# A change to a kernel

A Trainium2 kernel in Tile. Each change is traced through the code before it is run; then its result is given, and at the end why.

## The inputs

From the reference program:

~~~python
kernel_name = 'mk_decoder_preln_d1_seqx_r4_af1ab0'
~~~

The reference program's inputs, by name, type and shape:

~~~text
x: float32 [2, 512, 1024]
ctx_4096: float32 [2, 1024, 1024]
L0_attn_w_qkv: float32 [1536, 1024]
L0_attn_b_qkv: float32 [1536]
L0_attn_w_o: float32 [1024, 1024]
L0_attn_b_o: float32 [1024]
L0_xattn_x1_scale: float32 [1]
L0_xattn_x1_zp: float32 [1]
L0_xattn_x2_scale: float32 [1]
L0_xattn_x2_zp: float32 [1]
L0_ffn_W_org: float32 [1024, 1024]
L0_ffn_lora_down: float32 [8, 1024, 64]
L0_ffn_lora_up: float32 [8, 64, 1024]
L0_ffn_lora_keys: float32 [8, 128]
L0_ffn_Wq: float32 [128, 1024]
~~~

## The kernel

This version passes the check below.

~~~python
import math
from contextlib import ExitStack
import concourse.bass as bass
import concourse.tile as tile
from concourse import mybir
from concourse.masks import make_identity
from concourse._compat import with_exitstack
F32 = mybir.dt.float32
BF16 = mybir.dt.bfloat16
AF = mybir.ActivationFunctionType
ALU = mybir.AluOpType
AX = mybir.AxisListType
P = 128
B, S, D = 2, 512, 1024
NH, NKV, HD = 32, 8, 32
CTX = 1024
E, R = 8, 64
KD = 128
NT = S // P
NK = D // P
NC = NH * HD // P
KV = NKV * HD
EPS = 1e-5
QMIN, QMAX = 0.0, 255.0
ROUND = 1.5 * 2.0**23
MASKED = -1e20
BIG = 3.0e38
HALF = 128.0
IN_ORDER = {
    getattr(mybir.EngineType, n) for n in ('PE', 'DVE', 'Activation', 'Pool')
}
NS = 3
QUERIES = ((3,), (2,), (1, 0))
KEYS = ((0,), (1,), (2, 3))
SLOT_S = (3.4, 2.9, 3.8)
SLOT_T = (0.8, 1.6, 0.8)
SIDE = (3.4, 3.8, 3.2)
FILL_1 = 123.0
FILL_2 = 90.0
@with_exitstack
def kernel_body(
    ctx: ExitStack,
    tc: tile.TileContext,
    x: bass.AP,
    cx: bass.AP,
    wqT: bass.AP,
    wkvT: bass.AP,
    bqk: bass.AP,
    bv: bass.AP,
    woT: bass.AP,
    bo: bass.AP,
    qp: bass.AP,
    worgT: bass.AP,
    down: bass.AP,
    up: bass.AP,
    keysT: bass.AP,
    wqfT: bass.AP,
    cos: bass.AP,
    sin: bass.AP,
    out: bass.AP,
):
    nc = tc.nc
    ctx.enter_context(tc.manual_schedule(engines=IN_ORDER))
    stack = ctx.enter_context(ExitStack())
    pool = lambda name, bufs, on=stack, **kw: on.enter_context(tc.tile_pool(name=name, bufs=bufs, **kw))
    PSUM = bass.MemoryType.PSUM
    const = pool("const", 1)
    ring = pool("ring", 1)
    act = pool("act", 3)
    xres = pool("xres", 1)
    xnp = pool("xn", 2)
    small = pool("small", 2)
    ps_mm = pool("ps_mm", 3, space=PSUM)
    attn = ExitStack()
    kvp = pool("kv", 2, attn)
    qtp = pool("qt", 8, attn)
    rope = pool("rope", 1, attn)
    ptp = pool("pt", 1, attn)
    msp = pool("ms", 3, attn)
    rows = pool("rows", 2, attn)
    ps_sc = pool("ps_sc", 1, attn, space=PSUM)
    ps_pv = pool("ps_pv", 1, attn, space=PSUM)
    def constant(shape, name, dtype=F32):
        return const.tile(shape, dtype, tag=name, name=name)
    def load_x(dst, i):
        nc.sync.dma_start(dst, x[i * P : (i + 1) * P, :])
    xt = [xres.tile([P, D], F32, tag=f"x{t}", name=f"x0_{t}") for t in range(NT)]
    load_x(xt[0], 0)
    ident = constant([P, P], "ident")
    make_identity(nc, ident)
    identb = constant([P, P], "identb", BF16)
    nc.vector.tensor_copy(identb, ident)
    ones = constant([P, P], "ones")
    nc.gpsimd.memset(ones, 1.0)
    onesb = constant([P, P], "onesb", BF16)
    nc.gpsimd.memset(onesb, 1.0)
    power = constant([P, 1], "power")
    nc.gpsimd.memset(power, -0.5)
    mask = constant([P, S], "mask", BF16)
    nc.gpsimd.memset(mask, 0.0)
    nc.gpsimd.affine_select(
        out=mask[:, S - P :],
        in_=mask[:, S - P :],
        compare_op=ALU.is_ge,
        fill=MASKED,
        base=0,
        pattern=[[-1, P]],
        channel_multiplier=1,
    )
    spread = constant([P, P], "spread", BF16)
    nc.gpsimd.memset(spread, 1.0)
    for sign, base in ((1, -3), (-1, 5)):
        nc.gpsimd.affine_select(
            out=spread,
            in_=spread,
            compare_op=ALU.is_ge,
            fill=0.0,
            base=base,
            pattern=[[-32 * sign, 4], [0, 32]],
            channel_multiplier=sign,
        )
    terms = []
    for i in range(2):
        m = constant([P, NT, 4, 32], f"terms{i}", BF16)
        nc.gpsimd.memset(m, 0.0)
        terms.append(m)
    def load_tiles(src, name, cols, per, width, where):
        rows = src.shape[0]
        tiles = []
        for j in range(rows // P // per):
            w = where([P, per, width], f"{name}{j}")
            nc.sync.dma_start(
                w, src[j * per * P : (j + 1) * per * P, cols].rearrange("(c p) n -> p c n", p=P)
            )
            tiles.append(w)
        return lambda k: tiles[k // per][:, k % per, :]
    def load_rows(src, name, where):
        n = src.shape[1]
        return load_tiles(src, name, slice(0, n), 1024 // n, n, where)
    def ring_a(shape, name, dtype=F32):
        return ring.tile(shape, dtype, tag="a", bufs=4, name=name)
    def ring_b(shape, name, dtype=F32):
        return ring.tile(shape, dtype, tag="b", bufs=8, name=name)
    mm_pools = [ps_mm] * 3
    mm_count = [0]
    def mm(shape, name, dtype=F32):
        mm_count[0] += 1
        return mm_pools[mm_count[0] % len(mm_pools)].tile(shape, dtype, tag="mm", name=name)
    turn = [0]
    xn_done = []
    def evacuate(dst, src):
        turn[0] += 1
        if turn[0] % 2 or not xn_done or free[0]:
            nc.scalar.copy(dst, src)
        else:
            nc.vector.tensor_copy(dst, src)
    def moments(src, name):
        st = small.tile([P, 2, 6], F32, tag="bnst", name=f"st_{name}")
        for h in range(2):
            nc.vector.bn_stats(st[:, h, :], src[:, h * 512 : (h + 1) * 512])
        mv = small.tile([P, 2], F32, tag="mv", name=f"mv_{name}")
        nc.vector.bn_aggr(mv, st.rearrange("p a b -> p (a b)"))
        rstd = small.tile([P, 1], F32, tag="rstd", name=f"rstd_{name}")
        nc.vector.tensor_scalar(rstd, mv[:, 1:2], EPS, None, ALU.add)
        nc.gpsimd.tensor_tensor(rstd, rstd, power, ALU.pow)
        return mv[:, 0:1], rstd
    def normal(dst, src, mean, rstd):
        nc.vector.tensor_scalar(dst, src, mean, rstd, ALU.subtract, ALU.mult)
    def transpose_f32(dst, t, src, name):
        for g in range(NK // 4):
            ps = mm([P, 4, P], f"tr_{name}_{g}")
            for j in range(4):
                k = 4 * g + j
                nc.tensor.transpose(ps[:, j, :], src[:, k * P : (k + 1) * P], ident)
                yield 0.11
            evacuate(dst[:, 4 * g : 4 * g + 4, t * P : (t + 1) * P], ps)
    now = [0.0]
    done = {}
    def finish(key):
        done[key] = now[0]
    def ready(key, us):
        return key in done and now[0] >= done[key] + us
    queue = []
    credit = [0.0]
    at = [0.0]
    def step():
        key, gen = queue[0]
        try:
            us = next(gen)
            if us is None:
                return False
            credit[0] -= us
            now[0] += us
        except StopIteration:
            queue.pop(0)
            if key[0] != "q" and key[0] != "k":
                finish(key)
        return True
    def may_start():
        key = queue[0][0]
        if key == "post":
            return at[0] >= NC + 1.5
        return key[0] != "q" or key[1] <= at[0] + NC - 2.25
    def fill(us):
        credit[0] += us
        while queue and credit[0] > 0 and may_start():
            if not step():
                credit[0] = min(credit[0], 3.0)
                break
    def need(key):
        while key not in done:
            if any(k == key for k, _ in queue):
                step()
            else:
                side_piece()
    soon, side = [], []
    spare = [0.0]
    free = [False]
    def piece(us, fn, key=None, where=side, apart=False):
        where.append((us, fn, key, apart))
        if free[0]:
            side_piece()
    def side_piece():
        us, fn, key, _ = (soon or side).pop(0)
        fn()
        spare[0] -= us
        if key:
            finish(key)
    def side_work(us):
        spare[0] = min(spare[0], 1.0) + us
        begun = False
        while soon or (side and not (begun and side[0][3])):
            if spare[0] <= 0:
                break
            begun = begun or not soon
            side_piece()
    def force(key):
        while key not in done:
            side_piece()
    swap = [i ^ 1 for i in range(32)]
    xT, kTs, vs, qTs, wo = {}, {}, {}, {}, []
    def rotate(dst, ps, bias_col, key):
        name = "_".join(map(str, key))
        bias = bqk_sb[:, bias_col : bias_col + 1]
        bias_swapped = bsw_sb[:, bias_col : bias_col + 1]
        def first():
            sh = rope.tile([P, S], F32, tag="sh", name=f"sh_{name}")
            nc.vector.stream_shuffle(sh, ps, swap)
            nc.vector.scalar_tensor_tensor(sh, sh, bias_swapped, sin_sb, ALU.add, ALU.mult)
            def second():
                nc.vector.scalar_tensor_tensor(dst, ps, bias, cos_sb, ALU.add, ALU.mult)
                nc.vector.tensor_tensor(dst, dst, sh, ALU.add)
            soon.insert(0, (1.5, second, key, False))
        piece(1.5, first, None, soon)
    def g_project(dst, b, w, bias_col, key):
        ps = mm([P, S], "pj_" + "_".join(map(str, key)))
        for k in range(NK):
            nc.tensor.matmul(ps, w(k), xT[b][:, k, :], start=(k == 0), stop=(k == NK - 1))
            yield 0.86
        rotate(dst, ps, bias_col, key)
    def g_k(b, c):
        if b not in kTs:
            kTs[b] = kvp.tile([P, 2, S], F32, tag="kT", name=f"kT{b}")
        yield from g_project(kTs[b][:, c, :], b, wk[c], NC + c, ("k", b, c))
    def g_q(b, c):
        qTs[b, c] = qtp.tile([P, S], F32, tag="qT", name=f"qT{b}_{c}")
        yield from g_project(qTs[b, c], b, wq[c], c, ("q", b * NC + c))
        if b == B - 1:
            wo_k = ring_b([P, D], f"wo{c}")
            nc.sync.dma_start(wo_k, woT[c * P : (c + 1) * P, :])
            wo.append(wo_k)
    def g_v(b, tiles=range(NT)):
        if b not in vs:
            vs[b] = kvp.tile([P, NT, KV], F32, tag="v", name=f"v{b}")
        for t in tiles:
            ps = mm([P, KV], f"v_{b}_{t}")
            for k in range(NK):
                nc.tensor.matmul(
                    ps, xT[b][:, k, t * P : (t + 1) * P], wv(k), start=(k == 0), stop=(k == NK - 1)
                )
                yield 0.43
            nc.vector.tensor_tensor(vs[b][:, t, :], ps, bv_sb, ALU.add)
    wv = load_tiles(wkvT, "wv", slice(KV, 2 * KV), 4, KV, ring_a)
    for t in range(1, NT):
        load_x(xt[t], t)
    bv_sb = constant([P, KV], "bv_sb")
    nc.sync.dma_start(bv_sb, bv.broadcast_to([P, KV]))
    wk = [load_tiles(wkvT, f"wk{c}_", slice(c * P, (c + 1) * P), NK, P, ring_a) for c in range(2)]
    bqk_sb = constant([P, NC + 2], "bqk_sb")
    nc.sync.dma_start(bqk_sb, bqk)
    cos_sb = constant([P, S], "cos_sb")
    nc.sync.dma_start(cos_sb, cos)
    sin_sb = constant([P, S], "sin_sb")
    nc.sync.dma_start(sin_sb, sin)
    wq = [load_tiles(wqT, f"wq{c}_", slice(c * P, (c + 1) * P), NK, P, ring_b) for c in range(2)]
    x1_raw = act.tile([P, NT, D], F32, tag="act", name="x1_raw")
    for t in range(NT):
        load_x(x1_raw[:, t, :], NT + t)
    wq += [load_tiles(wqT, f"wq{c}_", slice(c * P, (c + 1) * P), NK, P, ring_b) for c in range(2, NC)]
    qp_sb = constant([P, 4], "qp_sb")
    nc.sync.dma_start(qp_sb, qp.broadcast_to([P, 4]))
    keys_sb = constant([P, E], "keys_sb")
    nc.sync.dma_start(keys_sb, keysT)
    def load_bo(name):
        t = xnp.tile([P, D], F32, tag="xn", name=name)
        nc.scalar.dma_start(t, bo.broadcast_to([P, D]))
        return t
    def run(gen):
        for _ in gen:
            pass
    xT[0] = act.tile([P, NK, S], F32, tag="act", name="xT0")
    xn0 = []
    def norm_x0(t):
        xn0.append(xnp.tile([P, D], F32, tag="xn", name=f"xn_a{t}"))
        normal(xn0[t], xt[t], *moments(xt[t], f"a{t}"))
    norm_x0(0)
    norm_x0(1)
    for t in range(NT):
        run(transpose_f32(xT[0], t, xn0[t], f"a{t}"))
        if t + 2 < NT:
            norm_x0(t + 2)
        run(g_v(0, [t]))
    xn_done.append(True)
    bsw_sb = constant([P, NC + 2], "bsw_sb")
    nc.vector.stream_shuffle(bsw_sb, bqk_sb, swap)
    bo_sb = load_bo("bo0")
    def norm_x1(t):
        mean, rstd = moments(x1_raw[:, t, :], f"a{NT + t}")
        normal(x1_raw[:, t, :], x1_raw[:, t, :], mean, rstd)
    norm_x1(0)
    norm_x1(1)
    for c in range(2):
        run(g_k(0, c))
        need(("k", 0, c))
        norm_x1(2 + c)
    run(g_q(0, 0))
    need(("q", 0))
    def add_bo(xi, bo_sb):
        nc.vector.tensor_tensor(xi, xi, bo_sb, ALU.add)
    for t in range(NT):
        piece(1.4, lambda t=t: add_bo(xt[t], bo_sb))
    inv_s = constant([P, 2], "inv_s")
    nc.vector.reciprocal(inv_s[:, 0:1], qp_sb[:, 0:1])
    nc.vector.reciprocal(inv_s[:, 1:2], qp_sb[:, 2:3])
    z_off = constant([P, 2], "z_off")
    for w in range(2):
        nc.vector.tensor_scalar(
            z_off[:, w : w + 1], qp_sb[:, 2 * w + 1 : 2 * w + 2], -1.0, HALF, ALU.mult, ALU.add
        )
    s12 = constant([P, 1], "s12")
    nc.vector.tensor_tensor(s12, qp_sb[:, 0:1], qp_sb[:, 2:3], ALU.mult)
    zs = constant([P, 2], "zs")
    nc.vector.tensor_scalar(zs, z_off, s12, None, ALU.mult)
    zz = constant([P, 1], "zz")
    nc.vector.tensor_scalar(zz, z_off[:, 0:1], zs[:, 1:2], float(CTX), ALU.mult, ALU.mult)
    def g_x1():
        xT[1] = act.tile([P, NK, S], F32, tag="act", name="xT1")
        for t in range(NT):
            yield from transpose_f32(xT[1], t, x1_raw[:, t, :], f"a{NT + t}")
    scale = 1.0 / math.sqrt(HD)
    stats, mT, invs, pts, pvs, oT = {}, {}, {}, {}, {}, {}
    def row(s):
        return slice(32 * s, 32 * s + 32)
    def scores(g, j):
        b, c = divmod(g, NC)
        if g not in stats:
            stats[g] = small.tile([P, NT, 4, 2], F32, tag="stats", name=f"stats{g}")
        sc = ps_sc.tile([P, 4, S], F32, tag="sc", name=f"sc{g}_{j}")
        parts = []
        at_col = 0
        for t in QUERIES[j]:
            klen = (t + 1) * P
            part = slice(at_col, at_col + klen)
            at_col += klen
            parts.append((t, klen, part))
            for s in range(4):
                nc.tensor.matmul(
                    sc[:, s, part],
                    qTs[b, c][row(s), t * P : (t + 1) * P],
                    kTs[b][row(s), c // 4, :klen],
                    start=True,
                    stop=True,
                )
        now[0] += 0.2 + 0.86 * at_col / S
        for s in range(4):
            for t, klen, part in parts:
                ms = msp.tile([P, S], F32, tag="ms", name=f"ms{g}_{t}_{s}")
                least = stats[g][:, t, s, 0:1]
                nc.vector.tensor_tensor_reduce(
                    out=ms[:, :klen],
                    in0=sc[:, s, part],
                    in1=mask[:, S - klen :],
                    scale=-scale,
                    scalar=BIG,
                    op0=ALU.add,
                    op1=ALU.min,
                    accum_out=least,
                )
                nc.scalar.activation(
                    ms[:, :klen],
                    ms[:, :klen],
                    AF.Exp,
                    bias=least,
                    scale=-1.0,
                    accum_out=stats[g][:, t, s, 1:2],
                )
    def split(g):
        st = stats.pop(g)
        nc.vector.reciprocal(st[:, :, :, 1], st[:, :, :, 1])
        nc.gpsimd.tensor_scalar(st[:, :, :, 0], st[:, :, :, 0], 1.0 / scale, None, ALU.mult)
        term = terms[g % 2][:, :, :, 0:6].rearrange("p t s (w i) -> p t s w i", i=3)
        nc.gpsimd.tensor_copy(term[..., 0], st)
        nc.gpsimd.tensor_tensor(st, st, term[..., 0], ALU.subtract)
        nc.gpsimd.tensor_copy(term[..., 1], st)
        nc.gpsimd.tensor_tensor(term[..., 2], st, term[..., 1], ALU.subtract)
    def turn_terms(g):
        ps = mm([P, NT, P], f"tm{g}", BF16)
        for t in range(NT):
            nc.tensor.transpose(
                ps[:, t, :], terms[g % 2][:, t, :, :].rearrange("p a b -> p (a b)"), identb
            )
        mT[g] = rows.tile([P, S], BF16, tag="mT", name=f"mT{g}")
        nc.scalar.copy(mT[g], ps.rearrange("p a b -> p (a b)"))
    def spread_sums(g):
        invs[g] = mm([P, S], f"inv{g}")
        nc.tensor.matmul(invs[g], spread, mT[g], start=True, stop=True)
    def keep_sums(g):
        inv_sb = rows.tile([P, S], F32, tag="inv", name=f"inv_sb{g}")
        nc.scalar.copy(inv_sb, invs[g])
        invs[g] = inv_sb
    def weights(g, j):
        b, c = divmod(g, NC)
        sc = ps_sc.tile([P, 4, S], F32, tag="sc", name=f"st{g}_{j}")
        parts = []
        n = 0
        for kb in KEYS[j]:
            parts.append((kb, slice(n, n + S - kb * P)))
            n += S - kb * P
        for kb, part in parts:
            for s in range(4):
                nc.tensor.matmul(
                    sc[:, s, part],
                    kTs[b][row(s), c // 4, kb * P : (kb + 1) * P],
                    qTs[b, c][row(s), kb * P :],
                    start=True,
                    stop=False,
                )
            for s in range(4):
                nc.tensor.matmul(
                    sc[:, s, part],
                    onesb[32 * s : 32 * s + 3, :],
                    mT[g][32 * s : 32 * s + 3, kb * P :],
                    start=False,
                    stop=True,
                )
        now[0] += 0.2 + 1.1 * n / S
        pt = ptp.tile([P, 4, n], F32, tag=f"pt{j}", name=f"pt{g}_{j}")
        nc.scalar.activation(pt, sc[:, :, :n], AF.Exp, scale=scale)
        for kb, part in parts:
            diagonal = pt[:, :, part.start : part.start + P]
            nc.gpsimd.affine_select(
                out=diagonal,
                in_=diagonal,
                compare_op=ALU.is_ge,
                fill=0.0,
                base=0,
                pattern=[[0, 4], [1, P]],
                channel_multiplier=-1,
            )
        pts[g, j] = pt, parts
    def attend(g, j):
        b, c = divmod(g, NC)
        if j == 0:
            pvs[g] = ps_pv.tile([P, S], F32, tag="pv", name=f"pv{g}")
        pt, parts = pts.pop((g, j))
        for kb, part in parts:
            for s in range(4):
                h = 4 * (c // 4) + s
                nc.tensor.matmul(
                    pvs[g][row(s), kb * P :],
                    vs[b][:, kb, h * HD : (h + 1) * HD],
                    pt[:, s, part],
                    start=(kb == 0),
                    stop=(kb == NT - 1),
                )
        now[0] += 0.3 + 0.86 * parts[-1][1].stop / S
        if j == NS - 1:
            if c == 0:
                oT[b] = act.tile([P, NC, S], F32, tag="act", name=f"oT{b}")
            nc.vector.tensor_tensor(oT[b][:, c, :], pvs.pop(g), invs.pop(g), ALU.mult)
    q1T, x3T, q2, corr, xs, hs = {}, {}, {}, {}, {}, {}
    row_sum = {}
    def load_ctx(b, bufs, dst, where=None):
        width = bufs[0].shape[-1]
        parts = [(k, c) for k in range(CTX // P) for c in range(0, D, width)]
        n = len(parts)
        def load(i):
            if i < n:
                k, c = parts[i]
                nc.sync.dma_start(bufs[i % len(bufs)], cx[b][k * P : (k + 1) * P, c : c + width])
        def scaled(i):
            r = bufs[i % len(bufs)]
            nc.scalar.activation(r, r, AF.Identity, bias=qp_sb[:, 3:4], scale=inv_s[:, 1:2])
        def rounded(i):
            k, c = parts[i]
            if c == 0:
                q2[b, k] = dst(k)
            r = bufs[i % len(bufs)]
            nc.vector.tensor_scalar(r, r, QMIN, QMAX, ALU.max, ALU.min)
            nc.vector.tensor_scalar(
                q2[b, k][:, c : c + width], r, ROUND, ROUND + HALF, ALU.add, ALU.subtract
            )
        def begin():
            for i in range(len(bufs)):
                load(i)
        if where is not None:
            begin()
            for i in range(n):
                where.append(lambda i=i: (scaled(i), rounded(i), load(i + len(bufs))))
        else:
            piece(0.1, begin)
            piece(0.1, lambda: None, None, side, True)
            for i in range(n):
                piece(0.3, lambda i=i: scaled(i), None, side, True)
                piece(1.5, lambda i=i: (rounded(i), load(i + len(bufs))), None, side, True)
    def g_columns(b):
        corr[b] = const.tile([P, D], F32, tag="corr", name=f"corr{b}")
        for h in range(2):
            cols = slice(h * 512, (h + 1) * 512)
            ps = mm([P, 512], f"cs{b}_{h}")
            for k in range(CTX // P):
                nc.tensor.matmul(
                    ps, onesb, q2[b, k][:, cols], start=(k == 0), stop=(k == CTX // P - 1)
                )
                yield 0.22
            nc.scalar.activation(corr[b][:, cols], ps, AF.Identity, scale=zs[:, 0:1])
    def g_tokens(b, t, h, terms_, name, how):
        cols = slice(h * 512, (h + 1) * 512)
        ps = mm([P, 512], f"{name}{b}_{t}_{h}")
        for k, (l, r) in enumerate(terms_):
            nc.tensor.matmul(
                ps, l[:, t * P : (t + 1) * P], r[:, cols], start=(k == 0), stop=(k == len(terms_) - 1)
            )
            yield 0.22 if how == "ctx" else 0.86
        xh = xs[b][t][:, cols]
        if how == "ctx":
            nc.vector.scalar_tensor_tensor(xh, ps, s12, xh, ALU.mult, ALU.add)
        else:
            nc.vector.tensor_tensor(xh, xh, ps, ALU.add)
    a1, corrections = {}, {}
    def quantize_rows(b, t):
        name = f"b{b}_{t}"
        xi = xs[b][t]
        got = {}
        def begin():
            got["m"] = moments(xi, name)
        def scaled():
            mean, rstd = got["m"]
            nc.vector.tensor_scalar(rstd, rstd, inv_s[:, 0:1], None, ALU.mult)
            off = small.tile([P, 1], F32, tag="off", name=f"off_{name}")
            nc.vector.scalar_tensor_tensor(off, mean, rstd, qp_sb[:, 1:2], ALU.mult, ALU.subtract)
            got["x"] = xnp.tile([P, D], F32, tag="xn", name=f"xn_{name}")
            nc.vector.tensor_scalar(got["x"], xi, rstd, off, ALU.mult, ALU.subtract)
        def rounded():
            xn = got["x"]
            nc.vector.tensor_scalar(xn, xn, QMIN, QMAX, ALU.max, ALU.min)
            a = small.tile([P, D], BF16, tag="a1", name=f"a1_{name}")
            nc.vector.tensor_scalar(a, xn, ROUND, ROUND + HALF, ALU.add, ALU.subtract)
            a1[b, t] = a
            got["t"] = small.tile([P, 1], F32, tag="total", bufs=NT, name=f"total_{name}")
            nc.scalar.activation(xn, a, AF.Copy, accum_out=got["t"])
        def corrected():
            total = got["t"]
            nc.vector.tensor_scalar(total, total, zs[:, 1:2], zz, ALU.mult, ALU.add)
            nc.vector.scalar_tensor_tensor(xi, xi, total, corr[b], ALU.add, ALU.add)
        piece(1.9, begin)
        piece(1.5, scaled, None, side, True)
        piece(1.5, rounded, ("a1", b, t))
        corrections[b, t] = corrected
    def g_turn_a(b, t):
        force(("a1", b, t))
        if not q1T:
            both = act.tile([P, B, NK, S], BF16, tag="act", name="q1T")
            for i in range(B):
                q1T[i] = both[:, i, :, :]
        ps = mm([P, NK, P], f"ta{b}_{t}", BF16)
        for k in range(NK):
            nc.tensor.transpose(ps[:, k, :], a1[b, t][:, k * P : (k + 1) * P], identb)
            yield 0.06
        evacuate(q1T[b][:, :, t * P : (t + 1) * P], ps)
    x3 = {}
    x3p = [xnp]
    def norm_rows(b, t):
        got = {}
        def begin():
            got["m"] = moments(xs[b][t], f"c{b}_{t}")
        def end():
            x3[b, t] = x3p[0].tile([P, D], F32, tag="xn", name=f"xn_c{b}_{t}")
            normal(x3[b, t], xs[b][t], *got["m"])
        piece(1.9, begin)
        piece(1.0, end, ("x3", b, t), side, True)
    xsums = {}
    def g_turn_x(b, t):
        force(("x3", b, t))
        if b not in x3T:
            x3T[b] = act.tile([P, NK, S], F32, tag="act", name=f"x3T{b}")
            xsums[b] = small.tile([P, NT, NK], F32, tag="xsums", name=f"xsums{b}")
        yield from transpose_f32(x3T[b], t, x3.pop((b, t)), f"c{b}_{t}")
        nc.vector.tensor_reduce(
            xsums[b][:, t, :], x3T[b][:, :, t * P : (t + 1) * P], AX.X, ALU.add
        )
    coefs = {}
    NE = E * R // P
    kscale = 1.0 / (S * math.sqrt(KD))
    def g_route(b, wqf):
        xsum = small.tile([P, NK], F32, tag="xsum", name=f"xsum{b}")
        nc.vector.tensor_reduce(xsum, xsums[b].rearrange("p t k -> p k t"), AX.X, ALU.add)
        psq = mm([P, 1], f"psq{b}")
        for k in range(NK):
            nc.tensor.matmul(
                psq, wqf(k), xsum[:, k : k + 1], start=(k == 0), stop=(k == NK - 1)
            )
            yield 0.25
        qcol = small.tile([P, 1], F32, tag="qcol", name=f"qcol{b}")
        nc.vector.tensor_copy(qcol, psq)
        qrep = small.tile([P, P], F32, tag="a1", name=f"qrep{b}")
        nc.vector.tensor_scalar(qrep, ones, qcol, None, ALU.mult)
        coefs[b] = qrep
    def g_route2(b):
        pss = mm([P, E], f"pss{b}")
        nc.tensor.matmul(pss, coefs[b], keys_sb, start=True, stop=True)
        yield 0.3
        rmax = small.tile([P, 1], F32, tag="rmax", name=f"rmax{b}")
        nc.vector.tensor_reduce(rmax, pss, AX.X, ALU.max)
        nc.vector.tensor_scalar(rmax, rmax, -kscale, None, ALU.mult)
        ex = small.tile([P, E], F32, tag="ex", name=f"ex{b}")
        rden = small.tile([P, 1], F32, tag="rden", name=f"rden{b}")
        nc.scalar.activation(ex, pss, AF.Exp, bias=rmax, scale=kscale, accum_out=rden)
        nc.vector.reciprocal(rden, rden)
        coef = small.tile([P, NE], F32, tag="coef", name=f"coef{b}")
        pairs = ex.rearrange("p (j e) -> p j e", e=2)
        for e in range(2):
            half = slice(e * R, (e + 1) * R)
            nc.vector.tensor_scalar(
                coef[half, :], pairs[half, :, e], rden[half, :], None, ALU.mult
            )
        coefs[b] = coef
    tail = {}
    def g_hidden(b, j, wdown):
        if j % 2 == 0:
            hs[b, j // 2] = tail["hs"]([P, 2, S], f"hs{b}_{j // 2}")
        ps = mm([P, S], f"h{b}_{j}")
        for k in range(NK):
            nc.tensor.matmul(
                ps,
                wdown(k)[:, j * P : (j + 1) * P],
                x3T[b][:, k, :],
                start=(k == 0),
                stop=(k == NK - 1),
            )
            yield 0.86
        nc.scalar.activation(hs[b, j // 2][:, j % 2, :], ps, AF.Copy, scale=coefs[b][:, j : j + 1])
    units = []
    w = {}
    late = []
    def unit(key, deps, fn):
        units.append((key, deps, fn))
    def load(key, deps, fn):
        def run():
            w[key[0]] = fn()
            return iter(())
        unit(key, deps, run)
    tiles = range(NT)
    def all_of(name, b):
        return [((name, b, t, h), 0.0) for t in tiles for h in range(2)]
    def W(b, t, h):
        yield from g_tokens(b, t, h, [(oT[b][:, k, :], wo[k]) for k in range(NC)], "wo", "")
        if h:
            quantize_rows(b, t)
    def C(b, t):
        corrections.pop((b, t))()
        spare[0] -= 1.6
        for h in range(2):
            yield from g_tokens(
                b, t, h, [(q1T[b][:, k, :], q2[b, k]) for k in range(NK)], "ct", "ctx"
            )
        norm_rows(b, t)
    def base(b, t, h):
        yield from g_tokens(b, t, h, [(x3T[b][:, k, :], w["org"](k)) for k in range(NK)], "wb", "")
    def up_and_out(b, t, h):
        terms_ = [(hs[b, j // 2][:, j % 2, :], w["up"](j)) for j in range(NE)]
        yield from g_tokens(b, t, h, terms_, "up", "")
        if h:
            i = b * NT + t
            nc.sync.dma_start(out[i * P : (i + 1) * P, :], xs[b][t])
    def chain_units(b, turn_us, ct_us, x_us):
        unit(("cs", b), [(("q2", b), 3.0)], lambda: g_columns(b))
        for t in tiles:
            unit(("A", b, t), [(("a1", b, t), turn_us)], lambda t=t: g_turn_a(b, t))
            unit(
                ("C", b, t),
                [(("A", b, t), ct_us), (("cs", b), 1.5)],
                lambda t=t: C(b, t),
            )
            unit(("X", b, t), [(("x3", b, t), x_us)] + all_of("W", b), lambda t=t: g_turn_x(b, t))
    def w_units(b):
        for t in tiles:
            for h in range(2):
                unit(("W", b, t, h), [], lambda t=t, h=h: W(b, t, h))
    def g_post():
        while units:
            for i, (key, deps, fn) in enumerate(units):
                if all(ready(*d) for d in deps):
                    break
            else:
                if not free[0]:
                    yield None
                    continue
                i = min(
                    range(len(units)),
                    key=lambda i: sum(d[0] not in done for d in units[i][1]),
                )
                key, deps, fn = units[i]
                for d, _ in deps:
                    force(d)
            units.pop(i)
            yield from fn()
            finish(key)
            if free[0] and late:
                late.pop(0)()
    def q_work(i):
        return (("q", i), g_q(i // NC, i % NC))
    queue += [q_work(1), q_work(2), ("x1", g_x1()), q_work(3), ("v1", g_v(1)), (("k", 1, 0), g_k(1, 0))]
    queue += [q_work(i) for i in range(4, B * NC - 2)]
    queue += [(("k", 1, 1), g_k(1, 1))] + [q_work(i) for i in range(B * NC - 2, B * NC)]
    q2_tiles = {}
    def into(b):
        def dst(k):
            if k % 2 == 0:
                q2_tiles[b, k // 2] = (ring_a if b == 0 else tail["q2"])(
                    [P, 2, D], f"q2_{b}_{k // 2}", BF16
                )
            return q2_tiles[b, k // 2][:, k % 2, :]
        return dst
    fill(3.0)
    spare[0] = credit[0] = 0.0
    last = B * NC
    slots = sum(SLOT_S) + sum(SLOT_T)
    rate = FILL_1 / (NC * slots + SLOT_S[0] + SLOT_T[0] + SLOT_S[1] + SLOT_T[1])
    for g in range(last + 1):
        for j in range(NS):
            at[0] = g + j / NS
            if g == NC + 1 and j == 2:
                rate = FILL_2 / ((NC - 1) * slots + SLOT_S[2] + SLOT_T[2])
            if g < last:
                if j == 0:
                    need(("q", g))
                    if g == NC:
                        need(("k", 1, 0))
                    if g == NC + NC // 2:
                        need(("k", 1, 1))
                scores(g, j)
            fill(rate * SLOT_S[j])
            if j == 1 and g:
                spread_sums(g - 1)
            now_kb = (g - 2, NS - 1) if j == 0 else (g - 1, j - 1)
            last_kb = (g - 2, j + 1) if j < 2 else (g - 1, 0)
            if now_kb[0] >= 0:
                weights(*now_kb)
            if last_kb[0] >= 0:
                attend(*last_kb)
            if j == 1 and g:
                keep_sums(g - 1)
            side_work(SIDE[j])
            if j == 0 and g:
                turn_terms(g - 1)
            fill(rate * SLOT_T[j])
        if g < last:
            split(g)
        if g == 2:
            raws = [xnp.tile([P, D], F32, tag="xn", name=f"ctx_raw{i}") for i in range(2)]
            load_ctx(0, raws, into(0))
            piece(0.1, lambda: None, ("q2", 0))
        if g == NC - 1:
            xs[0] = xt
            chain_units(0, 2.0, 1.5, 2.0)
            w_units(0)
            queue.append(("post", g_post()))
    weights(last - 1, NS - 1)
    attend(last - 1, NS - 2)
    attend(last - 1, NS - 1)
    while soon or side:
        side_piece()
    attn.close()
    free[0] = True
    tailp = pool("tail", 1)
    ps_tail = pool("ps_tail", 5, space=PSUM)
    mm_pools[:] = [ps_mm, ps_tail, ps_tail, ps_mm, ps_tail, ps_tail, ps_mm, ps_tail]
    x3p[0] = pool("tail_x3", 2)
    def in_tail(tag, bufs):
        return lambda shape, name, dtype=F32: tailp.tile(shape, dtype, tag=tag, bufs=bufs, name=name)
    tail["q2"] = in_tail("q2", 4)
    tail["hs"] = in_tail("hs", 4)
    tail_x = in_tail("x1", 4)
    raw_tile = in_tail("raw", 4)
    qf_tile = in_tail("qf", 1)
    xs[1] = []
    bo_sb = load_bo("bo1")
    for t in range(NT):
        xi = tail_x([P, D], f"x1_{t}")
        load_x(xi, NT + t)
        xs[1].append(xi)
    raws = [raw_tile([P, S], f"raw{i}") for i in range(4)]
    for t in range(NT):
        late.append(lambda t=t: add_bo(xs[1][t], bo_sb))
    late.pop(0)()
    load_ctx(1, raws, into(1), late)
    late.append(lambda: finish(("q2", 1)))
    rest = units[:]
    units.clear()
    chain_units(1, 5.0, 3.0, 5.0)
    units.extend(rest)
    w_units(1)
    load(("org",), all_of("W", 1), lambda: load_rows(worgT, "worg", ring_b))
    load(("qf",), all_of("W", 1), lambda: load_rows(wqfT, "wqf", qf_tile))
    load(("down",), [(("C", 0, t), 0.0) for t in tiles], lambda: load_rows(down, "down", ring_a))
    for b in range(B):
        for t in tiles:
            for h in range(2):
                unit(
                    ("B", b, t, h),
                    [(("X", b, t), 4.0), (("org",), 0.0)],
                    lambda b=b, t=t, h=h: base(b, t, h),
                )
    for b in range(B):
        all_x = [(("X", b, t), 4.0) for t in tiles]
        unit(("R1", b), all_x + [(("qf",), 8.0)], lambda b=b: g_route(b, w["qf"]))
        unit(("R2", b), [(("R1", b), 4.0)], lambda b=b: g_route2(b))
    all_b = all_of("B", 0) + all_of("B", 1)
    load(("up",), all_b, lambda: load_rows(up, "up", ring_b))
    for b in range(B):
        for j in range(NE):
            unit(
                ("H", b, j),
                [(("R2", b), 0.0), (("down",), 0.0)],
                lambda b=b, j=j: g_hidden(b, j, w["down"]),
            )
    for b in range(B):
        for t in tiles:
            for h in range(2):
                unit(
                    ("U", b, t, h),
                    [(("H", b, NE - 1), 2.0), (("up",), 0.0)],
                    lambda b=b, t=t, h=h: up_and_out(b, t, h),
                )
    queue.append(("post", g_post()))
    while queue:
        step()
    for fn in late:
        fn()
_OUTS = [((B * S, D), "float32")]
def _layout(i):
    import numpy as np
    f32 = np.float32
    w, bias = np.asarray(i["L0_attn_w_qkv"]), np.asarray(i["L0_attn_b_qkv"])
    heads = [4 * (4 * (c // 4) + s) + c % 4 for c in range(NC) for s in range(4)]
    perm = np.concatenate([np.arange(h * HD, (h + 1) * HD) for h in heads])
    qd = NH * HD
    inv_freq = 1.0 / np.power(f32(10000.0), np.arange(0, HD, 2, dtype=f32) / f32(HD))
    ang = np.arange(S, dtype=f32)[None, :] * inv_freq.astype(f32)[:, None]
    cos = np.tile(np.repeat(np.cos(ang), 2, axis=0), (P // HD, 1))
    sign = np.tile(np.array([-1.0, 1.0], f32), P // 2)[:, None]
    sin = np.tile(np.repeat(np.sin(ang), 2, axis=0), (P // HD, 1)) * sign
    qk_bias = np.concatenate([bias[:qd][perm], bias[qd : qd + KV]])
    given = {
        "x": np.asarray(i["x"]).reshape(B * S, D),
        "ctx": np.asarray(i["ctx_4096"]),
        "wqT": w[:qd][perm].T,
        "wkvT": w[qd:].T,
        "bqk": qk_bias.reshape(NC + 2, P).T,
        "bv": bias[qd + KV :].reshape(1, KV),
        "woT": np.asarray(i["L0_attn_w_o"]).T[perm],
        "bo": np.asarray(i["L0_attn_b_o"]).reshape(1, D),
        "qp": np.concatenate(
            [np.asarray(i[f"L0_xattn_{n}"]).reshape(1) for n in ("x1_scale", "x1_zp", "x2_scale", "x2_zp")]
        ).reshape(1, 4),
        "worgT": np.asarray(i["L0_ffn_W_org"]).T,
        "down": np.asarray(i["L0_ffn_lora_down"]).transpose(1, 0, 2).reshape(D, E * R),
        "up": np.asarray(i["L0_ffn_lora_up"]).reshape(E * R, D),
        "keysT": np.asarray(i["L0_ffn_lora_keys"]).T,
        "wqfT": np.asarray(i["L0_ffn_Wq"]).T,
        "cos": cos.astype(f32),
        "sin": sin.astype(f32),
    }
    return {f"in_{n}_dram": np.ascontiguousarray(a) for n, a in given.items()}
def kernel(**inputs):
    import numpy as _np
    import concourse.bacc as _bacc
    import concourse.tile as _tile
    from concourse import mybir as _mybir
    from concourse.bass_utils import run_bass_kernel_spmd as _run
    nc = _bacc.Bacc("TRN2", target_bir_lowering=False, num_devices=1)
    arrays = _layout(inputs)
    args = []
    for name, a in arrays.items():
        args.append(nc.dram_tensor(name, a.shape, _mybir.dt.from_np(a.dtype), kind="ExternalInput").ap())
    for i, (shape, dtype) in enumerate(_OUTS):
        dt = _mybir.dt.from_np(_np.dtype(dtype))
        args.append(nc.dram_tensor(f"out_{i}_dram", shape, dt, kind="ExternalOutput").ap())
    with _tile.TileContext(nc) as tc:
        kernel_body(tc, *args)
    r = _run(nc, [arrays], core_ids=[0])
    return r.results[0]["out_0_dram"].reshape(B, S, D)
~~~

## The check

Each version is built for the chip and then run in the instruction-level simulator with its race detector on. The run must end, and the outputs must be finite and agree with the reference within bounds. A version can fail by a data race, a semaphore race, a deadlock, NaN or inf, wrong values, a read of memory that it has not written, or a refusal by the build. The simulator fills memory that was never written with NaN and refuses most reads of bytes that still belong to an earlier tile. Tile gives a tile its slot at its first write; tiles of one tag take their slots in the order in which the code first writes them, while other ready work may be reordered; a deadlock over slots is found when the kernel is built.

## Change 1, to the kernel above

~~~diff
--- before.py
+++ after.py
@@ -35,8 +35,8 @@
 SLOT_S = (3.4, 2.9, 3.8)
 SLOT_T = (0.8, 1.6, 0.8)
 SIDE = (3.4, 3.8, 3.2)
-FILL_1 = 123.0
-FILL_2 = 90.0
+FILL_1 = 113.0
+FILL_2 = 80.0
 @with_exitstack
 def kernel_body(
     ctx: ExitStack,
@@ -731,8 +731,8 @@
     def q_work(i):
         return (("q", i), g_q(i // NC, i % NC))
     queue += [q_work(1), q_work(2), ("x1", g_x1()), q_work(3), ("v1", g_v(1)), (("k", 1, 0), g_k(1, 0))]
-    queue += [q_work(i) for i in range(4, B * NC - 2)]
-    queue += [(("k", 1, 1), g_k(1, 1))] + [q_work(i) for i in range(B * NC - 2, B * NC)]
+    queue += [q_work(i) for i in range(4, NC + 1)]
+    queue += [(("k", 1, 1), g_k(1, 1))] + [q_work(i) for i in range(NC + 1, B * NC)]
     q2_tiles = {}
     def into(b):
         def dst(k):
~~~

### Trace

1. Hunk 1: `FILL_1` 123→113 and `FILL_2` 90→80. These scale `rate`, so they move only the program position of queued PE work. Hunk 2: `("k", 1, 1)` moves from behind q13 to behind q8 (NC = 8, B*NC = 16). The set q4..q15 is kept: `range(4, 9)` then `range(9, 16)`. Places touched by position: tag "a" of `ring` (4 slots), tag "b" (8), `qt` (8), `act` (3), `xn` (2), `mm`.

2. Numbers. One slot group is 10.1 + 3.2 = 13.3, and the divisor is 106.4 + 8.7 = 115.1. `rate` goes from 1.069 to 0.982, about 13.06 us per g against 14.2. A projection is 8 × 0.86 = 6.88, x1 3.52, v1 13.76. After the first `fill(3.0)`, 3.44 of q1 remains.
Cumulative ends: x1 13.84, v1 34.5, k10 41.4, q8 75.8, k11 82.6, q15 130.8.

3. Does k11 have its inputs at the new place? It reads `wk[1]`, loaded in the prologue, and `xT[1]`, made by `g_x1`, still ahead of it. `kTs[1]` exists because `("k", 1, 0)` remains earlier. Its reader, with `c // 4 == 1`, starts at g = 12, behind `need(("k", 1, 1))`. Closed.

4. Tag "a" holds wv0, wv1, wk0, wk1, and then the four `q2_0_*` tiles. The fourth, k = 6, takes wk1's slot, so a DVE write emitted before k11 could block in-order DVE. The ctx pieces are queued at the end of g = 2. `side[0][3]` allows one apart piece per `side_work` once begun, three calls per g: begin, marker and scaled0 in g = 3; then r0 s1 r1, s2 r2 s3, r3 s4 r4, s5 r5 s6; r6 at g = 8, j = 0 at the earliest. k11 ends near 82.6/13.06 = g 6.3. With the old order at the new rate it would have ended at 117/13.06, about 8.96, behind r6; the move makes room. wk0 is free by about g 3.2, before k = 4 at g = 6. wv ends at 34.5 < 39.2, inside g = 2.

5. `act`: oT0 is written at g = 2, j = 1 and needs x1_raw released. x1 ends at 13.84, near g 1.1. oT1, at g = 10, j = 1, takes xT0's slot, whose last reader is q7. q1T needs xT1 free; `post` stands behind q15 in the queue, so q15 is already emitted. q15 ends about 17.8/0.819 = 21.7 slot units after the rate change, near g 11.3, before its need at g = 15.

6. `qt`: q_i replaces q_{i-8}, last read by `weights(i-8, 2)` at g = i-6, j = 0. `may_start` admits q_i at i-6+1/3, and the queue now lags that limit. `need` meets no unfinished q. wo_c follows its own wq[c] reader. Closed.

7. Post work is about 78 us: W 55, cs 3.5, A 1.9, C 14, X 3.5. About 62 us fit before the tail, so some of batch 0 spills over. Could `xn`'s two slots cycle? x3(0,0) and x3(0,1) stay until X, which needs every W(0). Units are not preempted: C1 follows W(0,2,1), whose quantize pieces are queued first, so b2 gets its slot before x3(0,1). X0 precedes later A and C in the list, so it follows W(0,3,1) at once.

8. Tail: `load_bo("bo1")` on the ACT queue may wait for x3(0,0)'s slot, and `add_bo` holds DVE behind it. PE still has W(0,3,1), possibly A2's transposes, then X0: these need only PSUM slots (up to eight with `ps_tail`) and data already produced. X0 frees the slot without ACT or DVE. xn_b0_3 then waits on X1, whose transposes come next on PE; their evacuation is ACT, free by then.

9. `corr` has one slot: corr1 must follow every C(0,t). cs(1) waits for `finish(("q2", 1))`, the last of 20 remaining `late` entries, one per unit. About nine or ten leftover units and eight W(1) units come first, so C(0,3) precedes it. a1's two slots also hold: A(0,3) becomes ready before W(1,0,1) closes.

10. No operand, shape or arithmetic changes; accumulation order within each matmul group is the same. Forecast: a pass. The riskiest new ordering is the batch-0 spill into the tail with bo1 waiting on an `xn` slot; it closes because X0 comes straight after the last W(0). The wk1 slot closes by k11 at about g 6.3 against r6 at g 8.

Verdict before the run: it passes the check (chance of passing: 80 in 100).

### Result

The version passed the check.

## Why change 1 passed

A near version deadlocked:

~~~text
DeadlockException: Deadlock detected!
Tile q2_0_3_1862 (needed by I-1864, InstTensorScalarPtr from kernel.py::510) is waiting for a slot of tag 'a' of pool 'ring' (bufs=4); all of that tag's slots are held by q2_0_0_1123, q2_0_1_1362, q2_0_2_1618, wk1_0_144.
Tile wo6_2073 (needed by I-2074, InstDMACopy from kernel.py::270) is waiting for a slot of tag 'b' of pool 'ring' (bufs=8); all of that tag's slots are held by wo0_1403, wo1_1514, wo2_1590, wo3_1702, wo4_1780, wo5_1891, wq6_0_169, wq7_0_171.
Tile st7_0_1898 (needed by I-1899, InstMatmult from kernel.py::441) is waiting for a slot of tag 'sc' of pool 'ps_sc' (bufs=1); all of that tag's slots are held by sc8_1_1873.
[cut]
~~~

From that version to this one:

~~~diff
--- before.py
+++ after.py
@@ -732,6 +732,6 @@
         return (("q", i), g_q(i // NC, i % NC))
     queue += [q_work(1), q_work(2), ("x1", g_x1()), q_work(3), ("v1", g_v(1)), (("k", 1, 0), g_k(1, 0))]
-    queue += [q_work(i) for i in range(4, B * NC - 2)]
-    queue += [(("k", 1, 1), g_k(1, 1))] + [q_work(i) for i in range(B * NC - 2, B * NC)]
+    queue += [q_work(i) for i in range(4, NC + 1)]
+    queue += [(("k", 1, 1), g_k(1, 1))] + [q_work(i) for i in range(NC + 1, B * NC)]
     q2_tiles = {}
     def into(b):
~~~

Tag "a" has four slots. `q2_0_3` (k = 6) needs the one held by `wk1_0`, whose last reader is the `("k", 1, 1)` projection. The code's `manual_schedule(engines=IN_ORDER)` lists PE and DVE, so a waiting instruction stops all behind it.

In the near version k11 stood behind q13. The ids give the order: q2_0_3's write I-1864, then `sc8_1_1873`, then `wo5_1891` (issued after q13's matmuls), then I-1899. k11 follows q13. DVE stops at I-1864, so the DVE reads of sc8_1 behind it cannot free the one "sc" slot. I-1899 (st7_0) waits for that slot on PE, and the last k11 matmul, which would free wk1_0, follows it: in the old order that matmul is issued only once more than 116.1 us are filled, and 113.5 slot units, or 111.4 us, are filled before st7_0. wo6 is a further victim: it needs a "b" slot, and wq6 is freed only by q14, behind k11.

The moved `("k", 1, 1)` ends at 82.6 us of fill, in g = 6, j = 1, well before rounded(6) at g = 8, j = 0. In the starting kernel the faster rate protected the old order narrowly: 117.0/1.069 is 109.5 slot units, 3.1 into g = 8, inside the 3.4 filled before that `side_work`.

On a chip. No chip run of this version is shown, and a pass in the simulator leaves that open.

The trace in hindsight. The forecast was right. Step 4 decided it: wk1's slot, r6 at g = 8, and the old order late at the new rate.
Step 5, "17.8/0.819 = 21.7 slot units after the rate change, near g 11.3", is false. It takes 113 us as filled by then, but g = 0..8 plus two slots of g = 9 is 128.4 units, or 126.1 us. That leaves 4.7 us, 5.8 units, so q15 ends near g 10.1.
Step 7, "About 62 us fit before the tail", is false for the same reason: about 75 do.
Step 8, "PE still has W(0,3,1)", is then false too: the post work up to and with that unit is at most 70.6 us (W 55.0, cs 3.5, A0 to A2 1.4, C0 to C2 10.6), inside the 75. Step 9's "nine or ten leftover units" builds on the same spill and was a guess. The pass settles that the tail runs, not by which order.

To carry over. When a fill rate or queue order changes in a kernel with in-order engines, compare the point where a weight tile's last reader is issued with the point where the tile of its tag that needs its slot is first written.
